# A change to a kernel

A Trainium2 kernel in raw Bass. Each change is traced through the code before it is run; then its result is given, and at the end why.

## The inputs

From the reference program:

~~~python
kernel_name = 'mk_lm_tower_d1_tok_ids1024_r4_47531c'
~~~

The reference program's inputs, by name, type and shape:

~~~text
x: int32 [32, 128]
L0_tok_weight: float32 [50257, 256]
L0_attn_q_proj: float32 [256, 256]
L0_attn_k_proj: float32 [256, 256]
L0_attn_v_proj: float32 [256, 256]
L0_attn_o_proj: float32 [256, 256]
L0_ffn_wg: float32 [256, 8]
L0_ffn_W1: float32 [8, 256, 1024]
L0_ffn_b1: float32 [8, 1024]
L0_ffn_W2: float32 [8, 1024, 256]
L0_ffn_b2: float32 [8, 256]
~~~

## The kernel

This version passes the check below. Parts that the changes do not touch are left out, as marked.

~~~python
from contextlib import ExitStack
import concourse.bass as bass
from concourse import mybir
P = 128
F32 = mybir.dt.float32
F32R = mybir.dt.float32r
BF16 = mybir.dt.bfloat16
U32 = mybir.dt.uint32
I32 = mybir.dt.int32
ALU = mybir.AluOpType
ACT = mybir.ActivationFunctionType
AX_X = mybir.AxisListType.X
EPS = 1e-5
MASKED = -1e30
RING = 4
UNITS = 8
AHEAD = 6
ROW = 260
class Turn:
    def __init__(self, n, off, period):
        self.n, self.off, self.period = n, off, period
        self.slot = off % period
    def times(self, per, more=0):
        base = per * self.off + more
        return base if isinstance(self.n, int) else self.n * (per * self.period) + base
    def round(self, per, more=0):
        base = per * (self.off // self.period) + more
        return base if isinstance(self.n, int) else self.n * per + base
    def back(self, k):
        return Turn(self.n, self.off - k, self.period)
def wait(engine, semaphore, value):
    if isinstance(value, int) and value <= 0:
        return
    engine.wait_ge(semaphore, value)
def hold(engine, semaphore, value):
    wait(engine, semaphore, value)
    if not isinstance(value, int):
        engine.nop(nofuse=True)
def lm_block(nc, x, table, wq, wk, wv, wo, wg, W1, b1, W2, b2, out):
    NB, S = x.shape
    D = table.shape[1]
    E, _, F = W1.shape
    H, DK = 16, D // 16
    N = NB * S
    CAP = int(N / E * 1.25) + 1
    KC = D // P
    GB = 2
    NG = NB // GB
    GT = GB * S
    QUADS = H // 4
    PARTS = 3
    KS_ROWS = 6 * DK
    SCALE = float(DK) ** -0.5
    NT = 6
    TS = -(-CAP // NT)
    TS += TS % 2
    SL = NT * TS
    NH = SL // 2
    FC = F // P
    NOWHERE = 1 << 20
    assert S == P and TS <= P and NH <= 512
    tab = nc.dram_tensor("token_of_slot", [E * SL, 1], U32)
    rows = nc.dram_tensor("h_rows", [N, ROW], F32)
    qparts = [nc.dram_tensor(f"q_parts{i}", [PARTS, D, GT], BF16) for i in range(RING)]
    kparts = [nc.dram_tensor(f"k_parts{i}", [PARTS, D, GT], BF16) for i in range(RING)]
    outf = out.rearrange("b s d -> (b s) d")
    with ExitStack() as whole:
        def sb_in(scope):
            return lambda name, shape, dt: scope.enter_context(nc.sbuf_tensor(name, shape, dt))
        sb = sb_in(whole)
        def sem(name):
            return whole.enter_context(nc.semaphore(name))
        bank = {n: whole.enter_context(nc.psum_tensor(n, [P, 512], F32))
# ... lines 74 to 76 left out
        bPV, bM0, bM1, bM2 = bank["PV"], bank["M0"], bank["M1"], bank["M2"]
# ... lines 78 to 84 left out
        def load_experts(eng, e, q):
            eng.dma_start(raw[q][:, 0:KC * F].rearrange("p (k f) -> p k f", k=KC),
                          W1[bass.ds(e, 1)].rearrange("a (k p) f -> p (a k) f", p=P)).then_inc(d_raw[q], 16)
            eng.dma_start(raw[q][:, KC * F:].rearrange("p (c d) -> p c d", c=FC),
                          W2[bass.ds(e, 1)].rearrange("a (c p) d -> p (a c) d", p=P)).then_inc(d_raw[q], 16)
        attention_phase(nc, sb_in, sem, locals())
        expert_phase(nc, sb_in, sem, locals())
def attention_phase(nc, sb_in, sem, v):
    x, table, wq, wk, wv, wo, wg, b1, b2 = (v[n] for n in ("x", "table", "wq", "wk", "wv", "wo", "wg", "b1", "b2"))
    NB, S, D, E, H, DK, CAP, KC, GB, NG, GT, QUADS = (
        v[n] for n in ("NB", "S", "D", "E", "H", "DK", "CAP", "KC", "GB", "NG", "GT", "QUADS"))
    PARTS, KS_ROWS, SCALE, SL, FC, NOWHERE, N = (
        v[n] for n in ("PARTS", "KS_ROWS", "SCALE", "SL", "FC", "NOWHERE", "N"))
    tab, rows, qparts, kparts, outf, idx, d_idx, NT = (
        v[n] for n in ("tab", "rows", "qparts", "kparts", "outf", "idx", "d_idx", "NT"))
    bS, bC, bPV, bM0, bM1, bM2 = (v[n] for n in ("bS", "bC", "bPV", "bM0", "bM1", "bM2"))
    identf, biases, halfneg, raw, load_experts = (
        v[n] for n in ("identf", "biases", "halfneg", "raw", "load_experts"))
    BIG = float(NOWHERE)
    with ExitStack() as scope:
# ... lines 105 to 128 left out
        xn = sb("xn", [P, GB, D], F32)
        xth = sb("xth", [P, KC, GT], F32R)
        xtl = sb("xtl", [P, KC, GT], F32R)
        qp = sb("qp", [P, PARTS, KC, GT], BF16)
        kp = sb("kp", [P, PARTS, KC, GT], BF16)
        qr = sb("qr", [P, KC, GT], F32)
        kr = sb("kr", [P, KC, GT], F32)
        qs = [sb(f"qs{i}", [KS_ROWS + 1, H, GT], BF16) for i in range(RING)]
# ... lines 137 to 142 left out
        masked = sb("masked", [P, 4, S], BF16)
# ... lines 144 to 174 left out
        pe_bias, v_bias = sem("pe_bias"), sem("v_bias")
        pe_T, pe_Q, pe_K, pe_V, pe_S, pe_mT, pe_C, pe_PV, pe_OT, pe_oT, pe_O, pe_x2T, pe_lg, pe_rk = (
            sem("pe_" + n) for n in ("T", "Q", "K", "V", "S", "mT", "C", "PV", "OT", "oT", "O", "x2T", "lg", "rk"))
        a_xth, a_q1, a_q2, a_k1, a_k2, a_V, a_exp, a_nm, a_os, a_oth, a_x2t, a_ex = (
            sem("a_" + n) for n in ("xth", "q1", "q2", "k1", "k2", "V", "exp", "nm", "os", "oth", "x2t", "ex"))
        v_st1, v_mv1, v_ve1, v_xn, v_xtl, v_qr, v_kr, v_mx, v_rec, v_on, v_otl = (
            sem("v_" + n) for n in ("st1", "mv1", "ve1", "xn", "xtl", "qr", "kr", "mx", "rec", "on", "otl"))
        v_h1, v_st2, v_mv2, v_ve2, v_xn2, v_lmax, v_leq, v_first, v_dl, v_se, v_w = (
            sem("v_" + n) for n in ("h1", "st2", "mv2", "ve2", "xn2", "lmax", "leq", "first", "dl", "se", "w"))
        v_oh, v_cn, v_over, v_pl, v_pm, v_base, v_tid, v_pos = (
            sem("v_" + n) for n in ("oh", "cn", "over", "pl", "pm", "base", "tid", "pos"))
        p_q3, p_k3, p_sel, p_rs1, p_rs2 = (sem("p_" + n) for n in ("q3", "k3", "sel", "rs1", "rs2"))
        def group(n, off):
            if isinstance(n, int) and not 0 <= off < NG:
                return None
            return Turn(n, off, RING)
        FIRST = AHEAD + 1
        ROUNDS = (NG - 1 - FIRST) // RING
        AFTER = FIRST + RING * ROUNDS
        LAST = NG + AHEAD
        def steps(eng, step):
            for i in range(FIRST):
                step(0, i)
            with eng.Fori(0, ROUNDS) as n:
                for c in range(RING):
                    step(n, FIRST + c)
            for i in range(AFTER, LAST):
                step(0, i)
        def shift_unit(n, i, s, lag):
            d, u = divmod(s - lag, UNITS)
            return group(n, i + d), u
        S_LAG, C_LAG, PV_LAG = UNITS + 4, 2 * UNITS + 7, 3 * UNITS + 1
        def masked_by_dve(u):
            return u in (1, 4, 6)
        def weight_columns(w, m):
            bank = (bM1, bM2, bS[0], bS[1])[m]
            if m > 1:
                return [(w[:, :, :], bank[:, :].rearrange("p (k d) -> p k d", k=KC))]
            return [(w[:, k, c * P:(c + 1) * P].rearrange("p (d j) -> p d j", d=DK),
                     bank[:, k * D:(k + 1) * D].rearrange("p (j c d) -> p c d j", c=KC, d=DK)[:, c])
                    for k in range(KC) for c in range(KC)]
        block = scope.enter_context(nc.Block())
        @block.sync
        def _(sp):
            sp.dma_start(xi[:, :], x).then_inc(d_x, 16)
            for m, w in enumerate((wq, wk, wv, wo)):
                sp.dma_start(wraw[:, m], w.rearrange("(c p) d -> p c d", p=P)).then_inc(d_w, 16)
            sp.dma_start(wgs[:, :, :], wg.rearrange("(k p) e -> p k e", p=P)).then_inc(d_c, 16)
            sp.dma_start(bias_raw[0:E * FC, :], b1.rearrange("e (c p) -> (e c) p", p=P)).then_inc(d_c, 16)
            sp.dma_start(bias_raw[E * FC:, :], b2.rearrange("e (c p) -> (e c) p", p=P)).then_inc(d_c, 16)
            sp.wait_ge(g_set, 1)
            sp.dma_start(tab[:, :].rearrange("(p n) o -> p (n o)", p=96), nowhere[:, :]).then_inc(d_init, 16)
            sp.wait_ge(v_ones, 1)
            for i in range(RING):
                sp.dma_start(ks[i][KS_ROWS:KS_ROWS + 1, :, :], onesb[0:H * GT // P, :]).then_inc(d_ones, 16)
# ... lines 230 to 232 left out
            def stacks_q(parts, stacked, done):
                at = 0
                for part, times in enumerate((3, 2, 1)):
                    sp.dma_start(stacked[at:at + times * DK, :, :],
                                 parts[part].rearrange("(d h) t -> d h t", d=DK).unsqueeze(0)
                                 .to_broadcast([times, DK, H, GT])).then_inc(done, 16)
                    at += times * DK
            def stacks_k(parts, stacked, done):
                at = 0
                for count in (3, 2, 1):
                    sp.dma_start(stacked[at:at + count * DK, :, :],
                                 parts[0:count].rearrange("a (d h) t -> (a d) h t", d=DK)).then_inc(done, 16)
                    at += count * DK
            def step(n, i):
                g = group(n, i)
                if g:
                    hold(sp, pe_C, g.back(RING - 1).times(UNITS))
                    hold(sp, p_q3, g.times(1, 1))
                    sp.dma_start(qparts[g.slot][:, :, :].rearrange("a (p k) t -> p a (k t)", p=P),
                                 qp[:, :, :, :].rearrange("p a k t -> p a (k t)")).then_inc(d_qw, 16)
                    hold(sp, p_k3, g.times(1, 1))
                    sp.dma_start(kparts[g.slot][:, :, :].rearrange("a (p k) t -> p a (k t)", p=P),
                                 kp[:, :, :, :].rearrange("p a k t -> p a (k t)")).then_inc(d_kw, 16)
                g2 = group(n, i - 2)
                if g2:
                    hold(sp, a_nm, g2.times(1, 1))
                    hold(sp, pe_C, g2.back(RING - 1).times(UNITS))
                    sp.dma_start(qs[g2.slot][KS_ROWS:KS_ROWS + 1, :, :].rearrange("p h (b t) -> p (h b) t", b=GB),
                                 nm[g2.slot][:, :]).then_inc(d_sh[g2.slot], 16)
                if g:
                    hold(sp, d_qw, g.times(16, 16))
                    stacks_q(qparts[g.slot], qs[g.slot], d_q[g.slot])
                    hold(sp, d_kw, g.times(16, 16))
                    stacks_k(kparts[g.slot], ks[g.slot], d_k[g.slot])
                g = group(n, i - 6)
                if g:
                    hold(sp, v_w, g.times(1, 1))
                    hg = h[:, bass.ds(g.times(GB), GB), :]
                    sp.dma_start(rows[bass.ds(g.times(GT), GT), :].rearrange("(b p) c -> p b c", p=P),
                                 hg).then_inc(d_rows, 16)
                    sp.dma_start(outf[bass.ds(g.times(GT), GT), :].rearrange("(b p) c -> p b c", p=P),
                                 hg[:, :, 0:D]).then_inc(d_rows, 16)
# ... lines 275 to 279 left out
        def _(pool):
# ... lines 281 to 293 left out
            def store_slots(g, b):
                hold(pool, v_tid, g.times(1, 1))
                hold(pool, v_pos, g.times(1, 1))
                pool.indirect_dma_start(out=tab[:, :],
                                        out_offset=bass.IndirectOffsetOnAxis(ap=pos[:, b:b + 1], axis=0),
                                        in_=tid[:, b:b + 1], in_offset=None,
                                        bounds_check=E * SL - 1, oob_is_err=False).then_inc(d_tab, 16)
            def gather(g):
                wait(pool, d_g[g % RING], 16 * GB * (g // RING))
                for b in range(GB * g, GB * g + GB):
                    pool.indirect_dma_start(out=h[:, b, 0:D], out_offset=None, in_=table,
                                            in_offset=bass.IndirectOffsetOnAxis(ap=idt[:, b:b + 1], axis=0)
                                            ).then_inc(d_g[g % RING], 16)
# ... lines 307 to 318 left out
            def step(n, i):
                for s in range(UNITS):
                    g, u = shift_unit(n, i, s, C_LAG)
                    if g:
                        buf = pt[u % 4]
                        hold(pool, a_exp, g.times(UNITS, u + 1))
                        pool.affine_select(out=buf[:, :, :], in_=buf[:, :, :], compare_op=ALU.is_ge, fill=0.0,
                                           base=0, pattern=[[0, 4], [1, S]], channel_multiplier=-1
                                           ).then_inc(p_sel, 1)
                    g = group(n, i)
                    if g and s == 2:
                        wait(pool, a_q2, g.times(1, 1))
                        pool.tensor_tensor(qp[:, 2], qr[:, :, :], qp[:, 1], ALU.subtract).then_inc(p_q3, 1)
                    if g and s == 3:
                        wait(pool, a_k2, g.times(1, 1))
                        pool.tensor_tensor(kp[:, 2], kr[:, :, :], kp[:, 1], ALU.subtract).then_inc(p_k3, 1)
                    g = group(n, i + 1)
                    if g and s == 5:
                        wait(pool, v_ve1, g.times(1, 1))
                        pool.tensor_tensor(rs1[:, :], ve1[:, :], halfneg[:, 0:GB], ALU.pow).then_inc(p_rs1, 1)
                    g = group(n, i - 4)
                    if g and s == 7:
                        wait(pool, v_ve2, g.times(1, 1))
                        pool.tensor_tensor(mv2[:, :, 1], ve2[:, :], halfneg[:, 0:GB], ALU.pow).then_inc(p_rs2, 1)
                    g = group(n, i - 6)
                    if g and s in (4, 6):
                        store_slots(g, s // 5)
                    if isinstance(n, int) and gathers and s in (1, 4, 6):
                        gather(gathers.pop(0))
            steps(pool, step)
        @block.scalar
        def _(act):
# ... lines 351 to 355 left out
            def step(n, i):
                def scores(s):
                    g, u = shift_unit(n, i, s, C_LAG)
                    if g:
                        wait(act, pe_C, g.times(UNITS, u + 1))
                        wait(act, pe_PV, g.times(UNITS, u - 3))
                        act.activation(pt[u % 4][:, :, :], bC[u % 2][:, :].rearrange("p (j t) -> p j t", j=4),
                                       ACT.Exp, scale=SCALE).then_inc(a_exp, 1)
                def values(g, b):
                    if g:
                        wait(act, pe_PV, g.times(UNITS, 4 * b + 4))
                        act.activation(osb[b][:, :, :], bPV[:, :].rearrange("p (a t) -> p a t", a=QUADS),
                                       ACT.Copy).then_inc(a_os, 1)
                def first_part(g, done, src, parts, w_done, first_done):
                    wait(act, done, g.times(1, 1))
                    wait(act, w_done, g.times(16))
                    act.activation(parts[:, 0], src[:, :].rearrange("p (k t) -> p k t", k=KC), ACT.Copy
                                   ).then_inc(first_done, 1)
                def second_part(g, rest_done, parts, rest, second_done):
                    wait(act, rest_done, g.times(1, 1))
                    act.activation(parts[:, 1], rest[:, :, :], ACT.Copy).then_inc(second_done, 1)
                def from_bank(dst, src, done, g, signal):
                    wait(act, done, g.times(1, 1))
                    act.activation(dst[:, :, :], src[:, :].rearrange("p (k t) -> p k t", k=KC), ACT.Copy
                                   ).then_inc(signal, 1)
                g0, g2, g3, g4, g5, g6 = (group(n, i - k) for k in (0, 2, 3, 4, 5, 6))
                if g0:
# ... lines 383 to 410 left out
                if g0:
                    wait(act, pe_V, g0.times(1, 1))
                    wait(act, pe_PV, g0.back(RING - 1).times(UNITS))
                    act.activation(va[g0.slot][:, :, :, 0:DK].rearrange("p b h d -> p (b h) d"),
                                   bM1[:, :].rearrange("p (c d) -> p c d", d=DK), ACT.Copy).then_inc(a_V, 1)
# ... lines 416 to 418 left out
        def _(pe):
            pe.wait_ge(g_set, 2)
            pe.wait_ge(v_xf, 1)
            pe.transpose(bM0[:, 0:NB], xf[:, :], identf[0:NB, 0:NB]).then_inc(pe_id, 1)
            pe.wait_ge(d_w, 64)
            for m in range(4):
# ... lines 425 to 440 left out
            pe.wait_ge(g_set, 6)
            def passes(dst, lhs, rhs, last_of=None):
                pairs = [(a, b) for k in range(KC) for a, b in ((0, 0), (0, 1), (1, 0))]
                for m, (a, b) in enumerate(pairs):
                    k = m // 3
                    last = pe.matmul(dst, lhs[a](k), rhs[b](k), start=(m == 0), stop=(m == len(pairs) - 1))
                return last
            def turn4(dst, src):
                for k in range(KC):
                    for b in range(GB):
                        at = (k * GB + b) * P
                        last = pe.transpose(dst[:, at:at + P], src[:, b, k * P:(k + 1) * P], identf[:, :])
                return last
            def project(dst, m):
                for c in range(KC):
                    last = passes(dst[:, c * GT:(c + 1) * GT],
                                  [lambda k, w=w, c=c: w[m][:, k, c * P:(c + 1) * P] for w in (wh, wl)],
                                  [lambda k, t=t: t[:, k, :] for t in (xth, xtl)])
                return last
            def turn_values(dst, g, b):
                wait(pe, a_os, g.times(GB, b + 1))
                for a in range(QUADS):
                    last = pe.transpose(dst[:, a * P:(a + 1) * P], osb[b][:, a, :], identf[:, :])
                last.then_inc(pe_OT, 1)
            pe.wait_ge(v_xn, 1)
            turn4(bM0, xn).then_inc(pe_T, 1)
            def step(n, i):
                for s in range(UNITS):
                    g, u = shift_unit(n, i, s, S_LAG)
                    if g:
                        if u == 0:
                            wait(pe, d_q[g.slot], g.round(48, 48))
                            wait(pe, d_k[g.slot], g.round(48, 48))
                        dst, b = bS[u % 2], u // QUADS
                        wait(pe, v_mx, g.times(UNITS, u - 1))
                        if not masked_by_dve(u):
                            pe.matmul(dst[:, :], identb[:, :], maskb[:, :, :], start=True, stop=False)
                        for j in range(4):
                            hh = (u % QUADS) * 4 + j
                            last = pe.matmul(dst[:, j * S:(j + 1) * S],
                                             qs[g.slot][0:KS_ROWS, hh, b * S:(b + 1) * S],
                                             ks[g.slot][0:KS_ROWS, hh, b * S:(b + 1) * S],
# ... lines 483 to 485 left out
                    if g:
# ... lines 487 to 495 left out
                        last.then_inc(pe_C, 1)
                    g = group(n, i - 4)
                    if g and s == 2:
                        wait(pe, v_h1, g.times(1))
                        wait(pe, a_V, g.times(1, 4) if group(n, i - 1) else NG)
                        turn_values(bM1, g, 1)
                    if g and s == 3:
                        wait(pe, v_on, g.times(GB, GB))
                        turn4(bM1, on).then_inc(pe_oT, 1)
                    g = group(n, i)
                    if g and s == 2:
                        wait(pe, a_nm, g.back(3).times(1, 1))
                        wait(pe, v_base, g.back(6).times(1, 2))
                        project(bM2, 1).then_inc(pe_K, 1)
                    g = group(n, i + 1)
                    if g and s == 7:
                        wait(pe, v_xn, g.times(1, 1))
                        wait(pe, v_qr, g.times(1))
                        wait(pe, v_on, g.back(4).times(GB, 1))
                        turn4(bM0, xn).then_inc(pe_T, 1)
                    g = group(n, i - 2)
                    if g and s == 4:
                        wait(pe, v_mx, g.times(UNITS, UNITS))
                        wait(pe, a_k1, g.times(1, 3) if group(n, i) else NG)
                        wait(pe, v_kr, g.times(1, 3) if group(n, i) else NG)
                        wait(pe, v_base, g.back(4).times(1, 2))
                        pe.transpose(bM2[0:GB * H, 0:S], mx[g.slot][:, :, :].rearrange("p h b -> p (h b)"), identf[:, :]).then_inc(pe_mT, 1)
                    g = group(n, i - 4)
                    if g and s == 5:
                        wait(pe, a_oth, g.times(1, 1))
                        wait(pe, v_otl, g.times(1, 1))
                        for b in range(GB):
                            last = passes(bM1[:, b * D:(b + 1) * D],
                                          [lambda k, t=t, b=b: t[:, k, b * S:(b + 1) * S] for t in (oth, otl)],
                                          [lambda k, w=w: w[3][:, k, :] for w in (wh, wl)])
                        last.then_inc(pe_O, 1)
                    g = group(n, i - 5)
                    if g and s == 5:
                        wait(pe, v_xn2, g.times(1, 1))
                        wait(pe, v_base, g.times(1, 1))
                        wait(pe, a_nm, g.times(1, 4) if group(n, i - 2) else NG)
                        turn4(bM2, xn2).then_inc(pe_x2T, 1)
                    if g and s == 6:
                        wait(pe, a_x2t, g.times(1, 1))
                        for b in range(GB):
                            for k in range(KC):
                                last = pe.matmul(bM2[:, b * E:(b + 1) * E], x2t[:, k, b * S:(b + 1) * S],
                                                 wgs[:, k, :], start=(k == 0), stop=(k == KC - 1))
                        last.then_inc(pe_lg, 1)
                    g = group(n, i - 6)
                    if g and s == 1:
                        wait(pe, v_oh, g.times(1, 1))
                        wait(pe, v_dl, g.times(1, 1))
                        pe.matmul(bM2[:, 0:E], trib[:, :], oh[:, 0, :], start=True, stop=True)
                        pe.matmul(bM2[:, E:2 * E], trib[:, :], oh[:, 1, :], start=True, stop=False)
                        pe.matmul(bM2[:, E:2 * E], onesb[:, :], oh[:, 0, :], start=False, stop=True)
                        pe.matmul(bM2[:, 2 * E:3 * E], onesb[:, :], oh[:, 0, :], start=True, stop=False)
                        pe.matmul(bM2[:, 2 * E:3 * E], onesb[:, :], oh[:, 1, :], start=False, stop=True
                                  ).then_inc(pe_rk, 1)
                    g = group(n, i)
                    if g and s == 1:
                        wait(pe, a_xth, g.times(1, 1))
                        wait(pe, v_xtl, g.times(1, 1))
                        project(bM0, 0).then_inc(pe_Q, 1)
                    g = group(n, i - 3)
                    if g and s == 6:
                        wait(pe, a_q1, g.times(1, 4) if group(n, i) else NG)
                        wait(pe, v_qr, g.times(1, 4) if group(n, i) else NG)
                        wait(pe, v_on, g.times(GB, -1))
                        turn_values(bM0, g, 0)
                    g = group(n, i)
                    if g and s == 6:
                        wait(pe, v_h1, g.back(4).times(1, 1))
                        wait(pe, a_V, g.times(1))
                        for b in range(GB):
                            last = passes(bM1[:, b * D:(b + 1) * D],
                                          [lambda k, t=t, b=b: t[:, k, b * S:(b + 1) * S] for t in (xth, xtl)],
                                          [lambda k, w=w: w[2][:, k, :] for w in (wh, wl)])
                        last.then_inc(pe_V, 1)
                    g, u = shift_unit(n, i, s, PV_LAG)
                    if g:
                        b = u // QUADS
                        if u == 0:
                            wait(pe, a_V, g.times(1, 1))
                        if u % QUADS == 0:
# ... lines 581 to 589 left out
        def _(dve):
# ... lines 591 to 597 left out
            dve.wait_ge(pe_id, 1)
            dve.tensor_copy(idt[:, :], bM0[:, 0:NB]).then_inc(v_idt, 1)
            for i in range(RING):
                last = dve.memset(va[i][:, :, :, DK:2 * DK], 1.0)
# ... lines 602 to 608 left out
            for m in range(4):
                dve.wait_ge(a_wh, m + 1)
                for (dst, src), (high, _) in zip(weight_columns(wl[m], m), weight_columns(wh[m], m)):
                    last = dve.tensor_tensor(dst, src, high.bitcast(F32), ALU.subtract)
                last.then_inc(v_wl, 1)
            dve.wait_ge(pe_bias, 1)
            dve.tensor_copy(biases[:, :], bC[0][:, 0:E * (FC + KC)]).then_inc(v_bias, 1)
            dve.wait_ge(v_cst, 6)
            def stats(g, st, mv, ve, s_st, s_mv, s_ve):
                for b in range(GB):
                    last = dve.bn_stats(st[:, b, :], h[:, bass.ds(g.times(GB, b), 1), 0:D].rearrange("p a d -> p (a d)"))
                last.then_inc(s_st, 1)
                hold(dve, s_st, g.times(1, 1))
                for b in range(GB):
                    last = dve.bn_aggr(mv[:, b, :], st[:, b, :])
                last.then_inc(s_mv, 1)
                wait(dve, s_mv, g.times(1, 1))
                dve.tensor_scalar(ve[:, :], mv[:, :, 1], EPS, None, ALU.add).then_inc(s_ve, 1)
            def normalise(g, dst, mv, rs, done):
                for b in range(GB):
                    last = dve.tensor_scalar(dst[:, b, :],
                                             h[:, bass.ds(g.times(GB, b), 1), 0:D].rearrange("p a d -> p (a d)"),
                                             mv[:, b, 0:1], rs(b), ALU.subtract, ALU.mult)
                last.then_inc(done, 1)
            def stats1(g):
                wait(dve, d_g[g.slot], g.round(16 * GB, 16 * GB))
                hold(dve, v_xn, g.times(1))
                stats(g, st1, mv1, ve1, v_st1, v_mv1, v_ve1)
            def norm1(g):
                wait(dve, p_rs1, g.times(1, 1))
                normalise(g, xn, mv1, lambda b: rs1[:, b:b + 1], v_xn)
            g0 = group(0, 0)
            stats1(g0)
            norm1(g0)
            def step(n, i):
                def maxima(s):
                    g, u = shift_unit(n, i, s, S_LAG)
                    if g:
                        if masked_by_dve(u):
                            hold(dve, pe_S, g.times(UNITS, u + 1))
                            for j in range(4):
                                head = (u % QUADS) * 4 + j
                                last = dve.tensor_tensor_reduce(
                                    masked[:, j, :], bS[u % 2][:, j * S:(j + 1) * S], maskb[:, 0, :], 1.0, -3e38,
                                    ALU.add, ALU.max, mx[g.slot][:, head, u // QUADS:u // QUADS + 1])
                            last.then_inc(v_mx, 1)
                            return
                        wait(dve, pe_S, g.times(UNITS, u + 1))
                        dve.tensor_reduce(mx[g.slot][:, 4 * (u % QUADS):4 * (u % QUADS) + 4, u // QUADS],
                                          bS[u % 2][:, :].rearrange("p (j t) -> p j t", j=4), AX_X, ALU.max
                                          ).then_inc(v_mx, 1)
                def low_part(g, dst, src, high, high_done, signal):
                    wait(dve, high_done, g.times(1, 1))
                    dve.tensor_tensor(dst[:, :, :], src[:, :].rearrange("p (k t) -> p k t", k=KC),
                                      high[:, :, :].bitcast(F32), ALU.subtract).then_inc(signal, 1)
                def rest_of(g, src, parts, rest, first_done, third_done, rest_done):
                    wait(dve, first_done, g.times(1, 1))
                    wait(dve, third_done, g.times(1))
                    dve.tensor_tensor(rest[:, :, :], src[:, :].rearrange("p (k t) -> p k t", k=KC), parts[:, 0],
                                      ALU.subtract).then_inc(rest_done, 1)
                def divide(g, b, bank):
                    src = bank[:, :].rearrange("p (h c) -> p h c", h=H)
                    wait(dve, pe_OT, g.times(GB, b + 1))
                    dve.reciprocal(rec[:, b, :], src[:, :, DK]).then_inc(v_rec, 1)
                    wait(dve, v_rec, g.times(GB, b + 1))
                    dve.tensor_tensor(on[:, b, :].rearrange("p (h d) -> p h d", h=H), src[:, :, 0:DK],
                                      rec[:, b, :].unsqueeze(2).to_broadcast([P, H, DK]), ALU.mult
                                      ).then_inc(v_on, 1)
                g0, g3, g4, g5, g6, nxt = (group(n, i - k) for k in (0, 3, 4, 5, 6, -1))
                if g0:
                    low_part(g0, xtl, bM0, xth, a_xth, v_xtl)
                maxima(0)
                if g6:
                    weigh(g6)
                maxima(1)
                if g6:
                    place(g6)
                if g0:
                    rest_of(g0, bM0, qp, qr, a_q1, p_q3, v_qr)
                maxima(2)
                if g4:
                    divide(g4, 1, bM1)
                if g0:
                    rest_of(g0, bM2, kp, kr, a_k1, p_k3, v_kr)
                maxima(3)
                if g4:
                    low_part(g4, otl, bM1, oth, a_oth, v_otl)
                if g5:
                    wait(dve, p_rs2, g5.times(1, 1))
                    dve.tensor_copy(h[:, bass.ds(g5.times(GB), GB), D + 1:D + 3], mv2[:, :, :])
                    normalise(g5, xn2, mv2, lambda b: mv2[:, b, 1:2], v_xn2)
                maxima(4)
                if nxt:
                    stats1(nxt)
                maxima(5)
                if g4:
                    wait(dve, pe_O, g4.times(1, 1))
                    hg = h[:, bass.ds(g4.times(GB), GB), 0:D]
                    dve.tensor_tensor(hg, bM1[:, :].rearrange("p (b d) -> p b d", b=GB), hg, ALU.add
                                      ).then_inc(v_h1, 1)
                if nxt:
                    norm1(nxt)
                maxima(6)
                if g3:
                    divide(g3, 0, bM0)
                if g4:
                    wait(dve, v_h1, g4.times(1, 1))
                    hold(dve, v_xn2, g4.times(1))
                    stats(g4, st2, mv2, ve2, v_st2, v_mv2, v_ve2)
                maxima(7)
                if g5:
                    route(g5)
            def spread(t):
                return t[:, :].unsqueeze(2).to_broadcast([P, GB, E])
            def route(g):
                lg = bM2[:, 0:GB * E].rearrange("p (b e) -> p b e", b=GB)
                wait(dve, pe_lg, g.times(1, 1))
                dve.tensor_reduce(lmax[:, :], lg, AX_X, ALU.max).then_inc(v_lmax, 1)
                wait(dve, v_lmax, g.times(1, 1))
                dve.tensor_tensor(leq[:, :, :], lg, spread(lmax), ALU.is_equal).then_inc(v_leq, 1)
                dve.tensor_tensor(dl[:, :, :], lg, spread(lmax), ALU.subtract).then_inc(v_dl, 1)
                wait(dve, v_leq, g.times(2, 1))
                dve.tensor_tensor(leq[:, :, :], leq[:, :, :], iota8[:, :, :], ALU.mult).then_inc(v_leq, 1)
                wait(dve, v_leq, g.times(2, 2))
                dve.tensor_reduce(first[:, :], leq[:, :, :], AX_X, ALU.min).then_inc(v_first, 1)
                wait(dve, v_first, g.times(1, 1))
                dve.tensor_tensor(oh[:, :, :], iota8[:, :, :], spread(first), ALU.is_equal).then_inc(v_oh, 1)
            def weigh(g):
                wait(dve, a_ex, g.times(1, 1))
                dve.tensor_reduce(se[:, :], ex[:, :, :], AX_X, ALU.add).then_inc(v_se, 1)
                wait(dve, v_se, g.times(1, 1))
                dve.reciprocal(h[:, bass.ds(g.times(GB), GB), D], se[:, :]).then_inc(v_w, 1)
            def place(g):
                wait(dve, pe_rk, g.times(1, 1))
                wait(dve, v_base, g.times(1, 1))
                rk = bM2[:, 0:GB * E].rearrange("p (b e) -> p b e", b=GB)
                dve.tensor_tensor(cn[:, :, :], rk, base[:, :].unsqueeze(1).to_broadcast([P, GB, E]), ALU.add
                                  ).then_inc(v_cn, 1)
                wait(dve, v_cn, g.times(1, 1))
                dve.tensor_tensor(base[:, :], bM2[:, GB * E:(GB + 1) * E], base[:, :], ALU.add).then_inc(v_base, 1)
                dve.tensor_tensor(over[:, :, :], cn[:, :, :], limit[:, :].unsqueeze(1).to_broadcast([P, GB, E]),
                                  ALU.is_gt).then_inc(v_over, 1)
                wait(dve, v_over, g.times(1, 1))
                dve.scalar_tensor_tensor(out=pl[:, :, :], in0=over[:, :, :], scalar=BIG, in1=cn[:, :, :],
                                         op0=ALU.mult, op1=ALU.add).then_inc(v_pl, 1)
                wait(dve, v_pl, g.times(1, 1))
                dve.tensor_tensor(pm[:, :, :], pl[:, :, :], oh[:, :, :], ALU.mult).then_inc(v_pm, 1)
                wait(dve, v_pm, g.times(1, 1))
                wait(dve, d_tab, g.times(16 * GB))
                dve.tensor_copy(tid[:, :], tid_all[:, bass.ds(g.times(GB), GB)]).then_inc(v_tid, 1)
                with nc.allow_low_precision(reason="slot numbers are whole and far below 2**24"):
                    dve.tensor_reduce(pos[:, :], pm[:, :, :], AX_X, ALU.add).then_inc(v_pos, 1)
            steps(dve, step)
def expert_phase(nc, sb_in, sem, v):
    D, E, KC, F, FC, SL, NT, TS, NH, N = (v[n] for n in ("D", "E", "KC", "F", "FC", "SL", "NT", "TS", "NH", "N"))
    rows, outf, idx, d_idx = v["rows"], v["outf"], v["idx"], v["d_idx"]
    bS, bC, bPV, bM0, bM1, bM2 = (v[n] for n in ("bS", "bC", "bPV", "bM0", "bM1", "bM2"))
    identf, biases, raw, d_raw, load_experts = (v[n] for n in ("identf", "biases", "raw", "d_raw", "load_experts"))
    up_bank = [bS[0], bS[1], bC[0], bC[1]]
    down_bank = [bPV, bM2]
    turn_bank = [bM0, bM1]
    back_bank = [bC[0], bC[1]]
    NU = 2 * FC
    DOWN = 2 * KC
    TURNS = NT // 2
    PIECES = 8
    PC = 2 * KC * F // PIECES
    assert KC * F == FC * D and TURNS % 2 == 1
    with ExitStack() as scope:
        sb = sb_in(scope)
# ... lines 779 to 798 left out
        def expert(n, off):
            if isinstance(n, int) and not 0 <= off < E:
                return None
            return Turn(n, off, 2)
        def steps(eng, step):
            step(0, 0)
            step(0, 1)
            with eng.Fori(0, (E - 4) // 2) as n:
                for c in range(2):
                    step(n, 2 + c)
            step(0, E - 2)
            step(0, E - 1)
        block = scope.enter_context(nc.Block())
        @block.sync
        def _(sp):
            for j in range(NT):
                sp.wait_ge(d_xs[0][j], 16)
            def step(n, i):
                e = expert(n, i + 2)
                if e:
                    hold(sp, a_weh, e.back(1).times(PIECES))
                    hold(sp, v_wel, e.back(1).times(PIECES))
                    load_experts(sp, e.times(1), e.slot)
            steps(sp, step)
            for j in range(NT):
                sp.wait_ge(d_out[j], 16 * E)
        @block.gpsimd
        def _(pool):
            def tokens_in(e):
                if not (isinstance(e.n, int) and e.off == 0):
                    last = e.back(1)
                    for j in range(NT):
                        hold(pool, d_xs[last.slot][j], last.round(16, 16))
                pool.tensor_copy(idx_in[:, :], idx[:, bass.ds(e.times(1), 1), :].rearrange("p a j -> p (a j)")
                                 ).then_inc(p_in, 1)
                hold(pool, p_in, e.times(1, 1))
            def tokens_out(e):
                for j in range(NT):
                    hold(pool, d_out[j], e.times(16))
                pool.tensor_copy(idx_out[:, :], idx[:, bass.ds(e.times(1), 1), :].rearrange("p a j -> p (a j)")
                                 ).then_inc(p_out, 1)
                hold(pool, p_out, e.times(1, 1))
            def fetch(e, j):
                pool.indirect_dma_start(out=xs[e.slot][:, j, :], out_offset=None, in_=rows[:, :],
                                        in_offset=bass.IndirectOffsetOnAxis(ap=idx_in[:, j:j + 1], axis=0),
                                        bounds_check=N - 1, oob_is_err=False).then_inc(d_xs[e.slot][j], 16)
# ... lines 845 to 853 left out
            def step(n, i):
                e, e2 = expert(n, i), expert(n, i + 2)
                tokens_out(e)
                if e2:
                    tokens_in(e2)
                for j in range(NT):
                    hold(pool, v_ys, e.times(NT, j + 1))
                    pool.indirect_dma_start(out=outf,
                                            out_offset=bass.IndirectOffsetOnAxis(ap=idx_out[:, j:j + 1], axis=0),
                                            in_=ys[j][:, :], in_offset=None,
                                            bounds_check=N - 1, oob_is_err=False).then_inc(d_out[j], 16)
                    if e2:
                        fetch(e2, j)
# ... lines 867 to 869 left out
            def split(e, c):
                q = e.slot
                wait(act, d_raw[q], e.round(32, 32))
                wait(act, e_down, e.back(1).times(DOWN))
                act.activation(wh[q][:, c * PC:(c + 1) * PC], raw[q][:, c * PC:(c + 1) * PC], ACT.Copy
                               ).then_inc(a_weh, 1)
            def turned(e, r):
                wait(act, e_turn, e.times(TURNS, r + 1))
                act.activation(xh[e.slot][:, :, 2 * r * TS:2 * (r + 1) * TS],
                               turn_bank[r % 2][:, 0:KC * 2 * TS].rearrange("p (k t) -> p k t", k=KC), ACT.Copy
                               ).then_inc(a_xh, 1)
# ... lines 881 to 885 left out
            def step(n, i):
                e, e1 = expert(n, i), expert(n, i + 1)
                def rounded(u):
                    half, f = divmod(u, FC)
                    cols = slice(half * NH, (half + 1) * NH)
                    wait(act, e_down, e.back(1).times(DOWN, (half + 1) * KC))
                    wait(act, a_gelu, e.times(NU, u + 1))
                    act.activation(hh[:, f, cols], gl[u % 4][:, :], ACT.Copy).then_inc(a_hh, 1)
                for u in range(NU):
                    wait(act, e_up, e.times(NU, u + 1))
                    hold(act, v_hl, e.times(NU, u - 3))
                    act.activation(gl[u % 4][:, :], up_bank[u % 4][:, 0:NH], ACT.Gelu,
                                   bias=biases[:, bass.ds(e.times(FC, u % FC), 1)]).then_inc(a_gelu, 1)
                    if u:
                        rounded(u - 1)
                rounded(NU - 1)
                pieces = iter(range(PIECES))
                for v, count in enumerate((3, 2, 2, 1)):
                    if e1:
                        for _ in range(count):
                            split(e1, next(pieces))
                    half, c = divmod(v, KC)
                    wait(act, e_down, e.times(DOWN, v + 1))
                    hold(act, e_back, e.times(NT))
                    act.activation(yt[:, c, half * NH:(half + 1) * NH], down_bank[v % 2][:, 0:NH], ACT.Identity,
                                   bias=biases[:, bass.ds(e.times(KC, E * FC + c), 1)]).then_inc(a_yt, 1)
                    if e1 and v < TURNS:
                        turned(e1, v)
# ... lines 914 to 916 left out
            def turn(e, r):
                wait(pe, v_exn, e.times(NT, 2 * r + 2))
                wait(pe, v_xl, e.times(TURNS, r - 1 if r == 2 else r))
                for k in range(KC):
                    for j in range(2):
                        at = (k * 2 + j) * TS
                        last = pe.transpose(turn_bank[r % 2][:, at:at + TS], xn[:, 2 * r + j, k * P:(k + 1) * P],
                                            identf[0:TS, 0:TS])
                last.then_inc(e_turn, 1)
            def back(e, j):
                wait(pe, a_yt, e.times(DOWN, KC * (1 + j // (NT // 2))))
                wait(pe, v_ys, e.times(NT, j - 1))
                if j < 2:
                    wait(pe, a_gelu, e.times(NU, NU))
                for c in range(KC):
                    last = pe.transpose(back_bank[j % 2][0:TS, c * P:(c + 1) * P], yt[:, c, j * TS:(j + 1) * TS],
                                        identf[:, :])
                last.then_inc(e_back, 1)
            for r in range(TURNS):
                turn(expert(0, 0), r)
            def step(n, i):
                e, e0, e1 = expert(n, i), expert(n, i - 1), expert(n, i + 1)
                q = e.slot
                w1 = [w[q][:, 0:KC * F].rearrange("p (k f) -> p k f", k=KC) for w in (wh, wl)]
                w2 = [w[q][:, KC * F:].rearrange("p (c d) -> p c d", c=FC) for w in (wh, wl)]
                xt = [xh[q], xl[q]]
                ht = [hh, hl]
                three = ((0, 0), (0, 1), (1, 0))
                for u in range(NU):
                    half, f = divmod(u, FC)
                    wait(pe, v_xl, e.times(TURNS, TURNS - 1 + half))
                    wait(pe, v_wel, e.times(PIECES, PIECES // 2))
                    wait(pe, a_gelu, e.times(NU, u - 3))
                    if u in (2, 3):
                        wait(pe, v_ys, e.times(NT, u - 3))
                    terms = [(k, a, b) for k in range(KC) for a, b in three]
                    for m, (k, a, b) in enumerate(terms):
                        last = pe.matmul(up_bank[u % 4][:, 0:NH], w1[a][:, k, f * P:(f + 1) * P],
                                         xt[b][:, k, half * NH:(half + 1) * NH],
                                         start=(m == 0), stop=(m == len(terms) - 1))
                    last.then_inc(e_up, 1)
                    if e0:
                        for j in ((3, 4), (5,))[u] if u < 2 else ():
                            back(e0, j)
                for v in range(DOWN):
                    half, d = divmod(v, KC)
                    wait(pe, v_hl, e.times(NU, FC * (half + 1)))
                    wait(pe, v_wel, e.times(PIECES, PIECES))
                    wait(pe, a_yt, e.times(DOWN, v - 1))
                    terms = [(c, a, b) for c in range(FC) for a, b in three]
                    for m, (c, a, b) in enumerate(terms):
                        last = pe.matmul(down_bank[v % 2][:, 0:NH], w2[a][:, c, d * P:(d + 1) * P],
                                         ht[b][:, c, half * NH:(half + 1) * NH],
                                         start=(m == 0), stop=(m == len(terms) - 1))
                    last.then_inc(e_down, 1)
                    for j in ((), (), (0, 1), (2,))[v]:
                        back(e, j)
                    if e1 and v < TURNS:
                        turn(e1, v)
# ... lines 976 to 979 left out
        def _(dve):
            dve.memset(xs[0][:, :, :], 0.0).then_inc(v_xs0, 1)
            def split(e, c):
                q = e.slot
                wait(dve, a_weh, e.times(PIECES, c + 1))
                dve.tensor_tensor(wl[q][:, c * PC:(c + 1) * PC], raw[q][:, c * PC:(c + 1) * PC],
                                  wh[q][:, c * PC:(c + 1) * PC].bitcast(F32), ALU.subtract).then_inc(v_wel, 1)
            def normalise(e, j):
                rows_of = xs[e.slot]
                wait(dve, d_xs[e.slot][j], e.round(16, 16))
                wait(dve, e_turn, e.times(TURNS))
                dve.tensor_scalar(xn[:, j, :], rows_of[:, j, 0:D], rows_of[:, j, D + 1:D + 2],
                                  rows_of[:, j, D + 2:D + 3], ALU.subtract, ALU.mult).then_inc(v_exn, 1)
            def turned(e, r):
                wait(dve, a_xh, e.times(TURNS, r + 1))
                at = slice(2 * r * TS, 2 * (r + 1) * TS)
                dve.tensor_tensor(xl[e.slot][:, :, at],
                                  turn_bank[r % 2][:, 0:KC * 2 * TS].rearrange("p (k t) -> p k t", k=KC),
                                  xh[e.slot][:, :, at].bitcast(F32), ALU.subtract).then_inc(v_xl, 1)
            e0 = expert(0, 0)
            for c in range(PIECES // 2):
# ... lines 1001 to 1015 left out
            def finish(e, j):
                wait(dve, e_back, e.times(NT, j + 1))
                wait(dve, d_out[j], e.times(16))
                dve.scalar_tensor_tensor(out=ys[j][:, :], in0=back_bank[j % 2][0:TS, 0:D],
                                         scalar=xs[e.slot][:, j, D:D + 1], in1=xs[e.slot][:, j, 0:D],
                                         op0=ALU.mult, op1=ALU.add).then_inc(v_ys, 1)
            def step(n, i):
                e, e0, e1 = expert(n, i), expert(n, i - 1), expert(n, i + 1)
                if e0:
                    for j in (3, 4, 5):
                        finish(e0, j)
                for u in range(NU):
                    half, f = divmod(u, FC)
                    cols = slice(half * NH, (half + 1) * NH)
                    wait(dve, a_hh, e.times(NU, u + 1))
                    dve.tensor_tensor(hl[:, f, cols], gl[u % 4][:, :], hh[:, f, cols].bitcast(F32), ALU.subtract
                                      ).then_inc(v_hl, 1)
                    if e1 and u >= NU - NT:
                        normalise(e1, u - NU + NT)
                pieces = iter(range(PIECES))
                for v, count in enumerate((2, 2, 2, 2)):
                    if e1:
                        for _ in range(count):
                            split(e1, next(pieces))
                    for j in ((), (), (0, 1), (2,))[v]:
                        finish(e, j)
                    if e1 and v < TURNS:
                        turned(e1, v)
# ... lines 1044 to 1046 left out
_INS = ["x", "L0_tok_weight", "L0_attn_q_proj", "L0_attn_k_proj", "L0_attn_v_proj", "L0_attn_o_proj",
        "L0_ffn_wg", "L0_ffn_W1", "L0_ffn_b1", "L0_ffn_W2", "L0_ffn_b2"]
def kernel(**inputs):
# ... lines 1050 to 1055 left out
    for name in _INS:
        a = _np.ascontiguousarray(inputs[name])
        arrays[f"in_{name}_dram"] = a
        args.append(nc.dram_tensor(f"in_{name}_dram", a.shape, _mybir.dt.from_np(a.dtype), kind="ExternalInput").ap())
    nb, s = inputs["x"].shape
    d = inputs["L0_tok_weight"].shape[1]
    args.append(nc.dram_tensor("out_0_dram", (nb, s, d), _mybir.dt.float32, kind="ExternalOutput").ap())
# ... lines 1063 to 1066 left out
~~~

## The check

Each version is built for the chip and then run in the instruction-level simulator with its race detector on. The run must end, and the outputs must be finite and agree with the reference within bounds. A version can fail by a data race, a semaphore race, a deadlock, NaN or inf, wrong values, a read of memory that it has not written, or a refusal by the build. The simulator fills memory that was never written with NaN and refuses most reads of bytes that still belong to an earlier tile.

## Change 1, to the kernel above

~~~diff
--- before.py
+++ after.py
@@ -205,7 +205,7 @@
             return group(n, i + d), u
         S_LAG, C_LAG, PV_LAG = UNITS + 4, 2 * UNITS + 7, 3 * UNITS + 1
         def masked_by_dve(u):
-            return u in (1, 4, 6)
+            return u in ()
         def weight_columns(w, m):
             bank = (bM1, bM2, bS[0], bS[1])[m]
             if m > 1:
@@ -542,6 +542,11 @@
                                 last = pe.matmul(bM2[:, b * E:(b + 1) * E], x2t[:, k, b * S:(b + 1) * S],
                                                  wgs[:, k, :], start=(k == 0), stop=(k == KC - 1))
                         last.then_inc(pe_lg, 1)
+                    g = group(n, i)
+                    if g and s == 1:
+                        wait(pe, a_xth, g.times(1, 1))
+                        wait(pe, v_xtl, g.times(1, 1))
+                        project(bM0, 0).then_inc(pe_Q, 1)
                     g = group(n, i - 6)
                     if g and s == 1:
                         wait(pe, v_oh, g.times(1, 1))
@@ -552,11 +557,6 @@
                         pe.matmul(bM2[:, 2 * E:3 * E], onesb[:, :], oh[:, 0, :], start=True, stop=False)
                         pe.matmul(bM2[:, 2 * E:3 * E], onesb[:, :], oh[:, 1, :], start=False, stop=True
                                   ).then_inc(pe_rk, 1)
-                    g = group(n, i)
-                    if g and s == 1:
-                        wait(pe, a_xth, g.times(1, 1))
-                        wait(pe, v_xtl, g.times(1, 1))
-                        project(bM0, 0).then_inc(pe_Q, 1)
                     g = group(n, i - 3)
                     if g and s == 6:
                         wait(pe, a_q1, g.times(1, 4) if group(n, i) else NG)
@@ -637,9 +637,14 @@
             def norm1(g):
                 wait(dve, p_rs1, g.times(1, 1))
                 normalise(g, xn, mv1, lambda b: rs1[:, b:b + 1], v_xn)
+            def low_part(g, dst, src, high, high_done, signal):
+                wait(dve, high_done, g.times(1, 1))
+                dve.tensor_tensor(dst[:, :, :], src[:, :].rearrange("p (k t) -> p k t", k=KC),
+                                  high[:, :, :].bitcast(F32), ALU.subtract).then_inc(signal, 1)
             g0 = group(0, 0)
             stats1(g0)
             norm1(g0)
+            low_part(g0, xtl, bM0, xth, a_xth, v_xtl)
             def step(n, i):
                 def maxima(s):
                     g, u = shift_unit(n, i, s, S_LAG)
@@ -657,10 +662,6 @@
                         dve.tensor_reduce(mx[g.slot][:, 4 * (u % QUADS):4 * (u % QUADS) + 4, u // QUADS],
                                           bS[u % 2][:, :].rearrange("p (j t) -> p j t", j=4), AX_X, ALU.max
                                           ).then_inc(v_mx, 1)
-                def low_part(g, dst, src, high, high_done, signal):
-                    wait(dve, high_done, g.times(1, 1))
-                    dve.tensor_tensor(dst[:, :, :], src[:, :].rearrange("p (k t) -> p k t", k=KC),
-                                      high[:, :, :].bitcast(F32), ALU.subtract).then_inc(signal, 1)
                 def rest_of(g, src, parts, rest, first_done, third_done, rest_done):
                     wait(dve, first_done, g.times(1, 1))
                     wait(dve, third_done, g.times(1))
@@ -675,16 +676,14 @@
                                       rec[:, b, :].unsqueeze(2).to_broadcast([P, H, DK]), ALU.mult
                                       ).then_inc(v_on, 1)
                 g0, g3, g4, g5, g6, nxt = (group(n, i - k) for k in (0, 3, 4, 5, 6, -1))
-                if g0:
-                    low_part(g0, xtl, bM0, xth, a_xth, v_xtl)
                 maxima(0)
                 if g6:
                     weigh(g6)
                 maxima(1)
+                if g0:
+                    rest_of(g0, bM0, qp, qr, a_q1, p_q3, v_qr)
                 if g6:
                     place(g6)
-                if g0:
-                    rest_of(g0, bM0, qp, qr, a_q1, p_q3, v_qr)
                 maxima(2)
                 if g4:
                     divide(g4, 1, bM1)
@@ -716,6 +715,8 @@
                     hold(dve, v_xn2, g4.times(1))
                     stats(g4, st2, mv2, ve2, v_st2, v_mv2, v_ve2)
                 maxima(7)
+                if nxt:
+                    low_part(nxt, xtl, bM0, xth, a_xth, v_xtl)
                 if g5:
                     route(g5)
             def spread(t):
~~~

### Trace

1. The hunks in order.
- `masked_by_dve` now returns `u in ()`, always false. This touches bS[0], bS[1], `maskb`, `masked`, `mx`, and the PE and DVE branches for u = 1, 4, 6.
- On PE at s == 1, `project(bM0, 0)` with waits on a_xth and v_xtl moves ahead of the rank matmuls into bM2 (waits v_oh, v_dl; signals pe_rk).
- The `low_part` definition moves out of `step`, and a call for group 0 is added after `norm1(g0)`. It touches xtl, xth, bM0, v_xtl.
- The old definition inside `step` is removed.
- `low_part(g0, ...)` leaves the start of the DVE step, and `rest_of(g0, bM0, ...)` moves ahead of `place(g6)`.
- `low_part(nxt, ...)` is added after `maxima(7)`, before `route(g5)`.

2. Masking. Does every unit still get exactly one mask? PE now issues `pe.matmul(dst[:, :], identb[:, :], maskb[:, :, :], start=True, stop=False)` for u = 0..7. DVE always takes the `tensor_reduce` branch. The start and stop flags of the score matmuls are in lines 483 to 485, left out. Units 0, 2, 3, 5, 7 already use this combination in both banks (u = 0, 2 in bS[0]; u = 3, 5, 7 in bS[1]), so units 1, 4, 6 become the same case provided the hidden flag follows the predicate. The mask matmul covers all 512 columns, one bank of fp32, with start set, so the stale bits of the bank are cleared. Adding 0 or about -1e30 before the max is the same arithmetic as the old `ALU.add, ALU.max`.

3. The bank and the count in that hunk. The wait `wait(pe, v_mx, g.times(UNITS, u - 1))` stands before the mask matmul. For u = 4 of group g it asks 8g+3, meaning units 0, 1, 2 are reduced; unit 2 was the last user of bS[0]. For u = 1 it asks 8g, meaning unit 7 of group g-1, the last user of bS[1]. Each unit adds one to v_mx in either branch. The `tensor_reduce` writes `mx[g.slot][:, 4*(u%4):..., u//4]`, the same four entries the four reductions wrote. The lost `hold` becomes a `wait(dve, pe_S, g.times(UNITS, u + 1))` on the one instruction that reads. `masked` merely becomes unused.

4. Counts of v_xtl. The prologue signals once, for group 0. Steps i = 0, 1, ... signal for group i+1. In the loop, i = 7 + c + 4n, and nxt has off = 8 + c, so a_xth is awaited at 4n + 9 + c, which is (i+1)+1. The highest looped i is AFTER-1, giving nxt = AFTER, at most NG-1, so no group is out of range. In the tail `group(0, i + 1)` is None at i = NG-1. The total is NG, each once, and PE's `wait(pe, v_xtl, g.times(1, 1))` matches.

5. xtl is now overwritten one step earlier. Can PE still be reading group i from it? Its readers in step i are Q at s = 1, K at s = 2 and V at s = 6. The new write waits for a_xth(i+1). The value of a_xth comes from ACT reading bM0 after pe_T(i+1); `turn4(bM0, xn).then_inc(pe_T, 1)` is issued at s = 7, after V. The Trainium skill says matmuls start and complete in program order, so pe_T(i+1) implies the V reads are finished. The ACT call raising a_xth is in lines 383 to 410, left out; `from_bank(dst, src, done, g, signal)` shows its shape. This WAR closes.

6. bM0 during the moved read. PE writes it next in Q of step i+1, which waits for v_xtl at i+2 and so for this very read. Before it, `turn_values(bM0, g, 0)` at s = 6 is read by `divide(g3, 0, bM0)`, and turn4 waits `v_on, g.back(4).times(GB, 1)` = 2(i-3)+1. ACT's read finishes before a_xth. No two engines meet in bM0.

7. Does the new wait at the end of DVE step i deadlock? It needs pe_T(i+1), hence PE at s = 7: `v_xn` from `norm1(nxt)`, `v_qr` = i+1 from `rest_of(g0)`, and `v_on` from `divide(g3, 0)`. All precede it on DVE. PE's score unit at s = 7 has u = 3 and needs v_mx through unit 1 of that group, already given. Pool at s = 4, 6 needs v_tid and v_pos from `place(g6)`, earlier in DVE step i. SP needs v_w from `weigh(g6)`, also earlier.

8. The other half of that cycle is ACT. `route(g5)` now follows the wait, so ACT must reach a_xth(i+1) without needing v_dl of group i-5. The printed ACT step opens with `if g0:` after forming g0, g2 to g6; its body and the exponent of `dl` are left out. The last printed ACT work of a step waits pe_V and pe_PV, neither fed by route. If the exponent belongs to g6 and follows the opening g0 block, v_dl(i-5) is first wanted after a_xth(i+1) is raised. The printed lines show no cycle, though this placement cannot be confirmed.

9. First trips. In the prologue, DVE does norm1(g0), which gives v_xn = 1. PE then transposes into bM0 and gives pe_T = 1; ACT enters step 0 and raises a_xth; DVE writes xtl. PE and ACT need nothing from DVE's step 0 for this as printed. At i = 0 the end of the step waits a_xth(1), PE s = 7, with v_qr at 1 given by step 0. `v_on` has a negative target and is skipped. A last trip, i = NG-2, has nxt = NG-1 and behaves alike.

10. PE's swap at s = 1. Q needs v_xtl(i), signalled at DVE step i-1 before route; rank needs v_oh(i-6) and v_dl(i-6) from that route. Does Q lose a guard once held by v_oh? Q writes only bM0, guarded in step 6. Rank writes bM2 still after v_oh, which follows the logit reads of route through leq and first, and v_dl. Sources trib, onesb and oh are unchanged.

11. DVE's swap. `rest_of` waits a_q1(i), which needs pe_Q(i). With Q ahead of rank on PE, no dependence on place exists there. Would K on PE block it? K at s = 2 comes after Q, so waiting `v_base, g.back(6).times(1, 2)` does not hold pe_Q. place needs pe_rk, which follows Q without any wait on v_qr. ACT between a_xth and a_q1 is left out, but no printed ACT wait uses a product of place. The wait on p_q3 at i concerns the previous group, finished by Pool in step i-1.

12. bM2 with the later place. K's write waits v_base = i-6+2, raised by the instruction reading `bM2[:, GB * E:(GB + 1) * E]`; the other bM2 read is earlier and finished through v_cn. ACT reads K's result only after pe_K. `limit`, `over`, `pl` and `pm` keep their own waits, and `rest_of` shares none of those buffers. Pool's q3 at s = 2 still waits a_q2, which follows v_qr.

13. Neighbours and legality. `low_part` is the same VectorE subtraction, with one PSUM input and one SBUF input of full partition height. It writes xtl, which neither maxima(7) nor route touches, and its source xth comes from ACT under a_xth. The new prologue call follows the definition, so the name exists.

14. Weighing. The diff moves one producer a step ahead and swaps both sides of the Q/rank pair consistently. The riskiest access is the early xtl write, closed by pe_T standing after V in PE order. The remaining risk is a wait cycle through the hidden ACT placement of the exponent, and the hidden start flag of the score matmuls. Neither is shown to fail; the version is expected to pass.

Verdict before the run: it passes the check (chance of passing: 87 in 100).

### Result

The version passed the check.

## Why change 1 passed

A near version failed with a data race:

~~~text
RaceCondition: Single-core race (core 0)
WRITE(masked) without proper synchronization with prior op WRITE(masked) which is DVE instruction #62, but this WRITE is only synchronized with DVE instructions through #61.
Prior Instruction I-4961 : DVE TENSOR_TENSOR_REDUCE_ADD_MAX wait:S[pe_S]>=4 out=[dt.bfloat16@masked_set:[[512, 128], [1, 128]], dt.float32@mx0_set+24:[[32, 128], [1, 1]]] in=[dt.float32@S1_set:[[512, 128], [1, 128]], dt.bfloat16@maskb_set:[[512, 128], [1, 128]], -300000000000000000000000000000000000000, 1] isa_opcode=174 verify=True op_name=TENSOR_TENSOR_REDUCE_ADD_MAX rd1_en=True subdim=0 shape=CustomDveShape.TTSS imm2=0.0 row=1 perf_max=0 stateful=False 
[cut]
~~~

From that version to this one (the hunks that bear on the fault; 6 others are left out):

~~~diff
--- before.py
+++ after.py
@@ -206,5 +206,5 @@
         S_LAG, C_LAG, PV_LAG = UNITS + 4, 2 * UNITS + 7, 3 * UNITS + 1
         def masked_by_dve(u):
-            return u in (1, 3, 4, 6)
+            return u in ()
         def weight_columns(w, m):
             bank = (bM1, bM2, bS[0], bS[1])[m]
~~~

The moved code's easiest break was the early write of `xtl`, now made at the end of step i while PE's Q, K and V passes of step i read it. `low_part` waits for a_xth. PE feeds that ACT read with `turn4(bM0, xn).then_inc(pe_T, 1)`, issued after V, and matmuls complete in program order (TensorE skill page).

The near version broke elsewhere, on the single `masked` buffer, with `return u in (1, 3, 4, 6)`. The named prior write waits pe_S>=4 and writes `mx0_set+24`, which is head 12 of unit 3 in group 0. The other write is likely unit 4's. PE scores unit 4 after `wait(pe, v_mx, g.times(UNITS, u - 1))`, a count of 3 that covers units 0 to 2. So unit 4's `hold(dve, pe_S, ...)` carries nothing about unit 3.

The deciding rule comes from the code and the message: pe_S for unit u proves the reductions only through u-2, and the checker does not accept DVE queue order alone. The kernel before the change used (1, 4, 6), spaced 3, 2 and 3 units round the group, so that chain covered each reuse. With `return u in ()` no unit writes `masked`, and the `tensor_reduce` calls of one group write different entries of `mx`.

The trace in hindsight. The forecast was right. For the moved code, step 5 decided it by placing pe_T after V's reads of `xtl`; steps 6, 7 and 11 close the bM0 reuse and the wait order. Step 3 saw only that `masked` is unused and did not derive the two-unit spacing that the near version broke. Step 2 rested on the left-out start flag of the score matmuls, step 5 on the left-out ACT call that raises a_xth, and step 8 on the left-out place of the exponent. The pass settles for the simulator that neither the flag nor ACT's order breaks this version; a chip was not run.

To carry over. When a predicate chooses which units write a shared single scratch buffer, compare the smallest gap between chosen units with how far back the semaphore chain proves completion. When a producer moves a step earlier, find the signal that follows the old value's last reader.
